# A change to a kernel

A Trainium2 kernel in Tile for eight cores. Each change is traced through the code before it is run; then its result is given, and at the end why.

## The inputs

From the reference program:

~~~python
kernel_name = 'mk_rec_standalone_d1_rec_r8_8570af'
_drawn_inputs = setup_float32
def setup_float32(seed: int=0):
    np.random.seed(seed)
    _w = jnp.asarray
    def _rec_inputs():
        import jax
        import jax.numpy as jnp
        _rk = jax.random.key(0)
        r_x = -0.000611745 + 1.00059 * jax.random.normal(jax.random.fold_in(_rk, 1), (512, 39, 32), jnp.float32)
        return r_x
    r_x = _rec_inputs()
    def _L0_rec_setup():
        import jax, jax.numpy as jnp
        import numpy as np
        LAYER_SIZE = [200, 200, 200]
        SPLIT_HALF = True
        key = jax.random.key(0)
        ks = jax.random.split(key, 8)
        B, F0, D = (256, 39, 32)
        field_nums = [F0]
        for i, s in enumerate(LAYER_SIZE):
            field_nums.append(s // 2 if SPLIT_HALF and i != len(LAYER_SIZE) - 1 else s)
        inp = {'x': jax.random.normal(ks[0], (B, F0, D), dtype=jnp.float32)}
        for i, s in enumerate(LAYER_SIZE):
            fan_in = field_nums[i] * F0
            scale = float(np.sqrt(6.0 / (fan_in + s)))
            inp[f'W{i}'] = jax.random.uniform(ks[1 + i], (fan_in, s), dtype=jnp.float32, minval=-scale, maxval=scale)
            inp[f'b{i}'] = jnp.zeros((s,), dtype=jnp.float32)
        return inp
    _L0_rec_all = _L0_rec_setup()
    _L0_rec_in = {k: v for k, v in _L0_rec_all.items() if k in ('W0', 'W1', 'W2', 'b0', 'b1', 'b2')}
    del _L0_rec_all
    return {'r_x': r_x, 'L0_rec_W0': _L0_rec_in['W0'], 'L0_rec_W1': _L0_rec_in['W1'], 'L0_rec_W2': _L0_rec_in['W2'], 'L0_rec_b0': _L0_rec_in['b0'], 'L0_rec_b1': _L0_rec_in['b1'], 'L0_rec_b2': _L0_rec_in['b2']}
def setup_float32(seed=0):
    import zlib
    import numpy as np
    out = dict(_drawn_inputs(seed))
    spreads = {'L0_rec_b0': (0.0, 0.1), 'L0_rec_b1': (0.0, 0.1), 'L0_rec_b2': (0.0, 0.1)}
    factors = {}
    for name, (base, spread) in spreads.items():
        noise = np.random.default_rng([zlib.crc32(name.encode()), seed]).standard_normal(out[name].shape)
        drawn = base * np.exp(spread * noise) if base else spread * noise
        out[name] = jnp.asarray(drawn.astype(out[name].dtype))
    for name, factor in factors.items():
        out[name] = (out[name] * factor).astype(out[name].dtype)
    return out
def setup_inputs():
    return {k: jnp.asarray(v).astype(jnp.bfloat16) for k, v in setup_float32(0).items()}
~~~

## The kernel

This version passes the check below.

~~~python
from contextlib import ExitStack
import ml_dtypes
import numpy as np
import concourse.bass as bass
from concourse import mybir
from concourse.masks import make_identity
BF = mybir.dt.bfloat16
F32 = mybir.dt.float32
MUL = mybir.AluOpType.mult
ADD = mybir.AluOpType.add
RELU = mybir.ActivationFunctionType.Relu
COPY = mybir.ActivationFunctionType.Copy
ET = mybir.EngineType
NB = 64
T = 512
NG = 4
F = 39
SUB = T // 128
NWARM = 16
LEAD = 10
NH = 5
def input_shard_spec():
    return {"r_x": (("core_a", "core_b", "hbm"), None, None)}
def l0_tables():
    lab = [c // 2 if c % 2 == 0 else 7 + c // 2 for c in range(13)]
    sel = np.zeros((117, 7, 117), np.float32)
    msk = np.zeros((117, 13), np.float32)
    idx = np.zeros((117, 9), np.uint32)
    for p in range(117):
        k, m = divmod(p, F)
        pi = lab[m % 13]
        for t in range(7):
            ina = t <= pi <= t + 6
            c = 2 * t if ina else (2 * t + 1 if t < 6 else 2 * pi + 1)
            n = 13 * k + c
            sel[n, t, p] = 1.0
            same = lab[c] == pi
            if t < 6:
                msk[p, t if ina else 6 + t] = 0.5 if same else 1.0
            else:
                msk[p, 12] = 0.0 if same else 1.0
                idx[p, 0] = m * F + n
                idx[p, 1] = n * F + m
            idx[p, 2 + t] = n * NG + 3
    return sel.reshape(117, 7 * 117).astype(ml_dtypes.bfloat16), msk, idx
def kernel(tc, ins, outs):
    nc = tc.nc
    x, out = ins["r_x"], outs[0]
    W = [ins["L0_rec_W0"], ins["L0_rec_W1"], ins["L0_rec_W2"]]
    B = [ins["L0_rec_b0"], ins["L0_rec_b1"], ins["L0_rec_b2"]]
    NT_ = NB * 32
    xd = nc.dram_tensor("xd", [40, NT_], BF)
    xr = xd[0:F, :].rearrange("m (g t) -> (m g) t", t=T)
    hd = [[nc.dram_tensor(f"hd{l}_{g}", [100, T], BF) for g in range(NG)] for l in range(2)]
    sel_np, msk_np, idx_np = l0_tables()
    selc = nc.inline_tensor(sel_np, "selc")
    idxc = nc.inline_tensor(idx_np, "idxc")
    mskc = nc.inline_tensor(msk_np, "mskc")
    SP, AC, PL = nc.sync, nc.scalar, nc.gpsimd
    with ExitStack() as es:
        con = es.enter_context(tc.tile_pool(name="con", bufs=1))
        zp = es.enter_context(tc.tile_pool(name="zp", bufs=7))
        z0p = es.enter_context(tc.tile_pool(name="z0p", bufs=14))
        wk = es.enter_context(tc.tile_pool(name="wk", bufs=4))
        pa = es.enter_context(tc.tile_pool(name="pa", bufs=4, space=bass.MemoryType.PSUM))
        pt = es.enter_context(tc.tile_pool(name="pt", bufs=3, space=bass.MemoryType.PSUM))
        po = es.enter_context(tc.tile_pool(name="po", bufs=1, space=bass.MemoryType.PSUM))
        ident = con.tile([128, 128], BF, name="ident")
        ones4 = con.tile([128, 188], BF, name="ones4")
        sel = con.tile([117, 7 * 117], BF, name="sel")
        msk = con.tile([117, 13], F32, name="msk")
        idx = con.tile([117, 9], mybir.dt.uint32, name="idx")
        XB = con.tile([117, 7, T], BF, name="XB")
        XA = con.tile([117, NT_], BF, name="XA")
        X = con.tile([128, 10, NT_], BF, name="X")
        XR = con.tile([64, NT_], BF, name="XR")
        WN = con.tile([117, 12, 200], BF, name="WN")
        WT = con.tile([117, 12, 200], BF, name="WT")
        WE = con.tile([117, 6, 200], BF, name="WE")
        GN = con.tile([117, 200], BF, name="GN")
        GT = con.tile([117, 200], BF, name="GT")
        gscr = con.tile([1, 1], BF, name="gscr")
        warm = con.tile([128, 256], BF, name="warm")
        W0 = con.tile([128, 7, 200], BF, name="W0")
        WL = [con.tile([128, 10, 3, 200], BF, name=f"WL{l}") for l in range(2)]
        WR = [con.tile([128, 200], BF, name=f"WR{l}") for l in range(2)]
        H = [con.tile([128, 3, T], BF, name=f"H{i}") for i in range(NH)]
        H9 = [con.tile([128, 3, T], BF, name=f"H9_{i}") for i in range(NH)]
        HR = [con.tile([64, T], BF, name=f"HR{i}") for i in range(NH)]
        zr = [con.tile([128, T], BF, name=f"zr{i}") for i in range(2)]
        zb = [con.tile([128, T], BF, name=f"zb{g}") for g in range(NG)]
        osum = po.tile([128, 400], F32, name="osum")
        mine = con.tile([64, 400], BF, name="mine")
        every = con.tile([64, 8, 400], BF, name="every")
        mine2 = con.tile([16, 200], BF, name="mine2")
        every2 = con.tile([16, 8, 200], BF, name="every2")
        es.enter_context(tc.manual_schedule(engines={ET.PE, ET.DVE, ET.Activation, ET.SP, ET.Pool}))
        def load_xa(g, eng):
            for mm in range(3):
                eng.dma_start(XA[F * mm:F * mm + F, g * T:(g + 1) * T].rearrange("m (b d) -> m b d", d=32),
                              x[g * T // 32:(g + 1) * T // 32].rearrange("b m d -> m b d"))
        w0 = W[0].rearrange("(m k c) o -> k m c o", k=3, c=13)
        w0t = W[0].rearrange("(k c m) o -> k m c o", k=3, c=13)
        CH = ((0, 6), (6, 12))
        def load_wn(eng):
            for k in range(3):
                eng.dma_start(WN[F * k:F * k + F, :, :], w0[k, :, 0:12, :])
        def load_wt(ch, eng):
            c0, c1 = CH[ch]
            for k in range(3):
                eng.dma_start(WT[F * k:F * k + F, c0:c1, :], w0t[k, :, c0:c1, :])
        def gather(out_ap, src, col):
            PL.indirect_dma_start(out_ap, None, src, bass.IndirectOffsetOnAxis(ap=idx[:, col:col + 1], axis=0))
        load_xa(0, SP)
        AC.dma_start(sel[:, 0:234], selc[:, 0:234])
        AC.dma_start(idx[:], idxc[:, :])
        AC.dma_start(sel[:, 234:], selc[:, 234:])
        load_wn(SP)
        AC.dma_start(msk[:], mskc[:, :])
        AC.dma_start(W0[117:118, 0, :], B[0].rearrange("(a o) -> a o", a=1))
        nc.vector.memset(warm[:], 1.0)
        for g in range(NG):
            nc.vector.memset(zb[g][96:128, :], 1.0)
        junk = wk.tile([128, 1], BF, name="junk")
        nc.scalar.activation(junk[:], warm[:, 0:1], COPY)
        def warm_pe(k):
            for _ in range(k):
                nc.tensor.matmul(osum[:, 0:256], warm[:, 0:128], warm[:], start=True, stop=True)
        warm_pe(NWARM)
        make_identity(nc, ident[:])
        PL.memset(ones4[:], 0.0)
        for c in range(4):
            PL.memset(ones4[32 * c:32 * c + 32, 60 + c:61 + c], 1.0)
        load_wt(0, SP)
        load_xa(1, SP)
        load_wt(1, SP)
        SP.dma_start(xd[0:F, :].rearrange("m (b d) -> m b d", d=32), x.rearrange("b m d -> m b d"))
        for k in range(3):
            SP.dma_start(XA[F * k:F * k + F, 2 * T:], xd[0:F, 2 * T:])
        gather(GN[:], W[0][:, :], 0)
        gather(GT[:], W[0][:, :], 1)
        PL.memset(XR[32:64, :], 1.0)
        for i in range(2):
            nc.vector.memset(WR[i][:], 0.0)
            nc.vector.memset(zr[i][64:128, :], 0.0)
        for i in range(NH):
            PL.memset(HR[i][32:64, :], 1.0)
        def bc(ap, n, reps):
            return ap.rearrange("c (o t) -> o c t", o=1).to_broadcast([n, ap.shape[0], ap.shape[1]])
        def rep(ap, n):
            return ap.rearrange("c (o t) -> c o t", o=1).to_broadcast([ap.shape[0], n, ap.shape[1]])
        def load_X(t0, t1, eng):
            for g in range(4):
                eng.dma_start(X[32 * g:32 * g + 32, 0:9, t0:t1], bc(xd[g:36:4, t0:t1], 32, 9))
            eng.dma_start(X[0:96, 9, t0:t1], rep(xd[36:39, t0:t1], 32))
            eng.dma_start(X[96:128, 9, t0:t1], xd[0:32, t0:t1])
            eng.dma_start(XR[0:39, t0:t1], xd[0:F, t0:t1])
            eng.dma_start(XR[39:60, t0:t1],
                          xd[32:39, t0:t1].rearrange("c (o t) -> o c t", o=1).to_broadcast([3, 7, t1 - t0]))
        def load_W(l, eng, step):
            w = W[l + 1]
            for j0 in range(0, 9, step):
                for g in range(4):
                    eng.dma_start(
                        WL[l][32 * g:32 * g + 32, j0:j0 + step, :, :],
                        w.rearrange("(m n) o -> m n o", n=100)[4 * j0 + g:4 * (j0 + step):4, 0:96, :]
                        .rearrange("j (q i) o -> q j (i o)", i=3))
            eng.dma_start(
                WL[l][0:96, 9, :, :],
                w.rearrange("(m n) o -> m n o", n=100)[36:39, 0:96, :].rearrange("m (q i) o -> m q (i o)", i=3))
            eng.dma_start(
                WL[l][96:128, 9, :, :],
                w.rearrange("(m n) o -> m n o", n=100)[0:32, 96:99, :].rearrange("m i o -> m (i o)"))
            eng.dma_start(WR[l][0:39, :], w.rearrange("(m n) o -> m n o", n=100)[:, 99, :])
            eng.dma_start(WR[l][39:60, :], w.rearrange("(m n) o -> n m o", n=100)[96:99, 32:39, :])
            eng.dma_start(WR[l][60:61, :], B[l + 1].rearrange("(a o) -> a o", a=1))
        load_X(0, T, SP)
        load_W(0, SP, 9)
        def gate(ap):
            PL.tensor_copy(gscr[:], ap)
        after = {(0, 2): lambda: load_X(T, 2 * T, PL), (1, 0): lambda: load_W(1, PL, 9),
                 (1, 1): lambda: load_X(2 * T, 3 * T, PL), (2, 0): lambda: load_X(3 * T, 4 * T, PL)}
        first = [True]
        zc = [0]
        def accs():
            return [pa.tile([128, 2, 200], F32, name="acc", tag="acc") for _ in range(SUB // 2)]
        def mm4(acc, ztile, K, wap, k, nk):
            for s in range(SUB):
                nc.tensor.matmul(
                    acc[s // 2][:, s % 2, :], ztile[0:K, s * 128:(s + 1) * 128], wap,
                    start=(k == 0 and s % 2 == 0), stop=(k == nk - 1), skip_group_check=True)
        hcnt = [0]
        hcur = {}
        def relu(l, g, acc):
            rr = []
            last = l == 2 and g == NG - 1
            for a in range(SUB // 2):
                r = wk.tile([128, 2, 200], BF, name="r", tag="r")
                if last and a == 1:
                    nc.scalar.activation(r[:, 0, :], acc[a][:, 0, :], RELU)
                    nc.vector.tensor_scalar_max(r[:, 1, :], acc[a][:, 1, :], 0.0)
                else:
                    nc.scalar.activation(r[:], acc[a][:], RELU)
                rr.append(r)
            return rr
        def finish(l, g, rr, last):
            if l < 2:
                tp = pt.tile([128, T], BF, name="tp", tag="tp")
                for s in range(SUB):
                    nc.tensor.transpose(tp[0:100, s * 128:(s + 1) * 128], rr[s // 2][:, s % 2, 0:100], ident[:])
                ht = wk.tile([128, T], BF, name="ht", tag="ht")
                nc.scalar.activation(ht[0:100, :], tp[0:100, :], COPY)
                h = hd[l][g]
                SP.dma_start(h[:, :], ht[0:100, :])
            if (l, g) in after:
                gate(rr[0][0:1, 0, 0:1])
                after[(l, g)]()
            lo, w = (100, 100) if l < 2 else (0, 200)
            if last:
                osum2 = pt.tile([128, 200], F32, name="osum2", tag="tp")
                for s in range(SUB):
                    nc.tensor.matmul(osum2[:], ones4[:, 60 - 4 * s:188 - 4 * s], rr[s // 2][:, s % 2, :],
                                     start=(s == 0), stop=(s == SUB - 1))
                return osum2
            for s in range(SUB):
                gs = g * SUB + s
                nc.tensor.matmul(
                    osum[:, 100 * l:100 * l + w], ones4[:, 60 - 4 * gs:188 - 4 * gs],
                    rr[s // 2][:, s % 2, lo:200], start=first[0],
                    stop=(l == 2 and g == NG - 2 and s == SUB - 1), skip_group_check=True)
                first[0] = False
            if l == 2 and g == NG - 2:
                gather1()
            if l < 2:
                b = hcnt[0] % NH
                hcnt[0] += 1
                for r in range(4):
                    SP.dma_start(H[b][32 * r:32 * r + 32, :, :], h[0:96, :].rearrange("(q i) t -> q i t", i=3))
                SP.dma_start(H9[b][96:128, :, :], bc(h[96:99, :], 32, 3))
                SP.dma_start(HR[b][0:39, :], h[99:100, :].to_broadcast([39, T]))
                SP.dma_start(HR[b][39:60, :], rep(h[96:99, :], 7))
                hcur[(l, g)] = b
        TO = (6, 0, 1, 2, 3, 4, 5)
        seq = [(g, t) for g in range(2) for t in TO] + [(g, t) for g in range(2, 4) for t in range(7)]
        zs, half = {}, {}
        def za(k):
            for _ in range(k):
                n = len(half)
                if n == 28:
                    return
                g, t = seq[n]
                if g == 3:
                    half[(g, t)] = XB[:, t, :]
                    continue
                ps = pt.tile([128, T], F32, name="ps", tag="tp")
                nc.tensor.matmul(ps[0:117, :], sel[:, 117 * t:117 * t + 117], XA[0:117, g * T:(g + 1) * T],
                                 start=True, stop=True)
                if n % 3 > 0 if n < 14 else n % 2:
                    xb = wk.tile([128, T], BF, name="xb", tag="xb")
                    nc.scalar.activation(xb[0:117, :], ps[0:117, :], COPY)
                    ps = xb
                half[(g, t)] = ps
        def zm(k):
            for _ in range(k):
                n = len(zs)
                if n == 28:
                    return
                g, t = seq[n]
                z = zb[g] if t == 0 else z0p.tile([128, T], BF, name="z0", tag="z0")
                (PL if n % 3 == 2 and n < 14 else nc.vector).tensor_tensor(
                    z[0:117, :], XA[0:117, g * T:(g + 1) * T], half[(g, t)][0:117, :], MUL)
                zs[(g, t)] = z
        def fold_add(ch):
            c0, c1 = CH[ch]
            nc.vector.tensor_tensor(WN[:, c0:c1, :], WN[:, c0:c1, :], WT[:, c0:c1, :], ADD)
        def fold_scale(ch):
            for t in range(3 * ch, 3 * ch + 3):
                nc.scalar.activation(WE[:, t, :], WN[:, 2 * t, :], COPY, scale=msk[:, t:t + 1])
        def fold_comb(ch):
            for t in range(3 * ch, 3 * ch + 3):
                nc.vector.scalar_tensor_tensor(
                    W0[0:117, t, :], WN[:, 2 * t + 1, :], msk[:, 6 + t:7 + t], WE[:, t, :], MUL, ADD)
        def fold6():
            nc.vector.scalar_tensor_tensor(W0[0:117, 6, :], GN[:], msk[:, 12:13], GT[:], MUL, ADD)
        pend = []
        def flush():
            return finish(*pend.pop(0)) if pend else None
        def allgather(dst, src):
            with tc.collective(replica_groups=[list(range(8))], shared_outs=[dst[:]], sems=1) as cc:
                (recv,) = cc.sems
                inc = cc.remote_dma_broadcast_einops(dst[:], src[:], remote_sem=recv, repeat="R p f -> S p R f")
                cc.wait_inc(recv, inc, acquire=[dst[:]])
        o3 = out.rearrange("(r p) f -> p r f", r=8)
        def gather1():
            nc.scalar.activation(mine[:], osum[0:64, :], COPY)
            allgather(every, mine)
            SP.dma_start(o3[:, :, 0:200], every[:, :, 0:200])
            SP.dma_start(o3[0:48, :, 200:400], every[0:48, :, 200:400])
        def layer(l, g):
            acc = accs()
            t0 = g * T
            b = hcur[(l - 1, g)]
            for j in range(10):
                z = zp.tile([128, 3, T], BF, name="z", tag="z")
                for p0, p1, hh in ((0, 128, H),) if j < 9 else ((0, 96, H), (96, 128, H9)):
                    nc.vector.tensor_tensor(
                        z[p0:p1], X[p0:p1, j:j + 1, t0:t0 + T].to_broadcast([p1 - p0, 3, T]), hh[b][p0:p1], MUL)
                for i in range(3):
                    mm4(acc, z[:, i, :], 128, WL[l - 1][:, j, i, :], 3 * j + i, 31)
                if j == 0:
                    flush()
            z = zr[zc[0] % 2]
            zc[0] += 1
            nc.vector.tensor_tensor(z[0:64, :], XR[0:64, t0:t0 + T], HR[b][0:64, :], MUL)
            mm4(acc, z, 128, WR[l - 1][:, :], 30, 31)
            pend.append((l, g, relu(l, g, acc), l == 2 and g == NG - 1))
        acc, cnt = {}, {}
        def lm(g, c):
            if g not in acc:
                acc[g], cnt[g] = accs(), 0
            K = 118 if c == 0 else 117
            mm4(acc[g], zs[(g, c)], K, W0[0:K, c, :], cnt[g], 7)
            cnt[g] += 1
            if cnt[g] == 7:
                pend.append((0, g, relu(0, g, acc[g]), False))
        for n in range(6):
            za(1)
            warm_pe(1)
            zm(1)
            if n == 3:
                fold6()
        fold_add(0)
        fold_scale(0)
        za(1)
        lm(0, 6)
        warm_pe(2)
        za(1)
        zm(1)
        fold_comb(0)
        zm(1)
        fold_add(1)
        mo = [(0, 0), (0, 1), (0, 2), (1, 6), (1, 0), (1, 1), (1, 2)] + [(g, c) for g in range(2) for c in range(3, 6)]
        mo += [(g, c) for g in range(2, 4) for c in range(7)]
        for n, (g, c) in enumerate(mo):
            lm(g, c)
            za(1)
            if n == 0:
                fold_scale(1)
            if n == 2:
                fold_comb(1)
            zm(1)
            if n == 4:
                for t in range(7):
                    gather(XB[:, t, :], xr, 2 + t)
            if (g, c) in ((1, 4), (2, 2), (3, 2)):
                flush()
        order = [(1, 0), (1, 1), (2, 0), (1, 2), (2, 1), (1, 3), (2, 2), (2, 3)]
        for l, g in order:
            layer(l, g)
        osum2 = flush()
        nc.vector.tensor_copy(mine2[:], osum2[0:16, :])
        allgather(every2, mine2)
        SP.dma_start(o3[48:64, :, 200:400], every2[:])
~~~

## The check

Each version is built for the chip and then run in the instruction-level simulator with its race detector on. The run must end, and the outputs must be finite and agree with the reference within bounds. A version can fail by a data race, a semaphore race, a deadlock, NaN or inf, wrong values, a read of memory that it has not written, or a refusal by the build. The simulator fills memory that was never written with NaN and refuses most reads of bytes that still belong to an earlier tile. Tile gives a tile its slot at its first write; tiles of one tag take their slots in the order in which the code first writes them, while other ready work may be reordered; a deadlock over slots is found when the kernel is built.

## Change 1, to the kernel above

~~~diff
--- before.py
+++ after.py
@@ -25,7 +25,7 @@
     lab = [c // 2 if c % 2 == 0 else 7 + c // 2 for c in range(13)]
     sel = np.zeros((117, 7, 117), np.float32)
     msk = np.zeros((117, 13), np.float32)
-    idx = np.zeros((117, 9), np.uint32)
+    idx = np.zeros((117, 2), np.uint32)
     for p in range(117):
         k, m = divmod(p, F)
         pi = lab[m % 13]
@@ -41,7 +41,6 @@
                 msk[p, 12] = 0.0 if same else 1.0
                 idx[p, 0] = m * F + n
                 idx[p, 1] = n * F + m
-            idx[p, 2 + t] = n * NG + 3
     return sel.reshape(117, 7 * 117).astype(ml_dtypes.bfloat16), msk, idx
 def kernel(tc, ins, outs):
     nc = tc.nc
@@ -50,7 +49,6 @@
     B = [ins["L0_rec_b0"], ins["L0_rec_b1"], ins["L0_rec_b2"]]
     NT_ = NB * 32
     xd = nc.dram_tensor("xd", [40, NT_], BF)
-    xr = xd[0:F, :].rearrange("m (g t) -> (m g) t", t=T)
     hd = [[nc.dram_tensor(f"hd{l}_{g}", [100, T], BF) for g in range(NG)] for l in range(2)]
     sel_np, msk_np, idx_np = l0_tables()
     selc = nc.inline_tensor(sel_np, "selc")
@@ -69,8 +67,7 @@
         ones4 = con.tile([128, 188], BF, name="ones4")
         sel = con.tile([117, 7 * 117], BF, name="sel")
         msk = con.tile([117, 13], F32, name="msk")
-        idx = con.tile([117, 9], mybir.dt.uint32, name="idx")
-        XB = con.tile([117, 7, T], BF, name="XB")
+        idx = con.tile([117, 2], mybir.dt.uint32, name="idx")
         XA = con.tile([117, NT_], BF, name="XA")
         X = con.tile([128, 10, NT_], BF, name="X")
         XR = con.tile([64, NT_], BF, name="XR")
@@ -135,16 +132,9 @@
         load_xa(1, SP)
         load_wt(1, SP)
         SP.dma_start(xd[0:F, :].rearrange("m (b d) -> m b d", d=32), x.rearrange("b m d -> m b d"))
-        for k in range(3):
-            SP.dma_start(XA[F * k:F * k + F, 2 * T:], xd[0:F, 2 * T:])
+        PL.memset(XR[32:64, :], 1.0)
         gather(GN[:], W[0][:, :], 0)
         gather(GT[:], W[0][:, :], 1)
-        PL.memset(XR[32:64, :], 1.0)
-        for i in range(2):
-            nc.vector.memset(WR[i][:], 0.0)
-            nc.vector.memset(zr[i][64:128, :], 0.0)
-        for i in range(NH):
-            PL.memset(HR[i][32:64, :], 1.0)
         def bc(ap, n, reps):
             return ap.rearrange("c (o t) -> o c t", o=1).to_broadcast([n, ap.shape[0], ap.shape[1]])
         def rep(ap, n):
@@ -161,6 +151,9 @@
             w = W[l + 1]
             for j0 in range(0, 9, step):
                 for g in range(4):
+                    if l == 0 and g == 3:
+                        for k in range(3):
+                            eng.dma_start(XA[F * k:F * k + F, 2 * T:], xd[0:F, 2 * T:])
                     eng.dma_start(
                         WL[l][32 * g:32 * g + 32, j0:j0 + step, :, :],
                         w.rearrange("(m n) o -> m n o", n=100)[4 * j0 + g:4 * (j0 + step):4, 0:96, :]
@@ -174,8 +167,8 @@
             eng.dma_start(WR[l][0:39, :], w.rearrange("(m n) o -> m n o", n=100)[:, 99, :])
             eng.dma_start(WR[l][39:60, :], w.rearrange("(m n) o -> n m o", n=100)[96:99, 32:39, :])
             eng.dma_start(WR[l][60:61, :], B[l + 1].rearrange("(a o) -> a o", a=1))
+        load_W(0, SP, 9)
         load_X(0, T, SP)
-        load_W(0, SP, 9)
         def gate(ap):
             PL.tensor_copy(gscr[:], ap)
         after = {(0, 2): lambda: load_X(T, 2 * T, PL), (1, 0): lambda: load_W(1, PL, 9),
@@ -240,7 +233,7 @@
                 SP.dma_start(HR[b][0:39, :], h[99:100, :].to_broadcast([39, T]))
                 SP.dma_start(HR[b][39:60, :], rep(h[96:99, :], 7))
                 hcur[(l, g)] = b
-        TO = (6, 0, 1, 2, 3, 4, 5)
+        TO = (0, 1, 2, 6, 3, 4, 5)
         seq = [(g, t) for g in range(2) for t in TO] + [(g, t) for g in range(2, 4) for t in range(7)]
         zs, half = {}, {}
         def za(k):
@@ -249,9 +242,6 @@
                 if n == 28:
                     return
                 g, t = seq[n]
-                if g == 3:
-                    half[(g, t)] = XB[:, t, :]
-                    continue
                 ps = pt.tile([128, T], F32, name="ps", tag="tp")
                 nc.tensor.matmul(ps[0:117, :], sel[:, 117 * t:117 * t + 117], XA[0:117, g * T:(g + 1) * T],
                                  start=True, stop=True)
@@ -327,19 +317,16 @@
             za(1)
             warm_pe(1)
             zm(1)
-            if n == 3:
-                fold6()
         fold_add(0)
         fold_scale(0)
         za(1)
-        lm(0, 6)
-        warm_pe(2)
+        warm_pe(3)
         za(1)
         zm(1)
         fold_comb(0)
         zm(1)
         fold_add(1)
-        mo = [(0, 0), (0, 1), (0, 2), (1, 6), (1, 0), (1, 1), (1, 2)] + [(g, c) for g in range(2) for c in range(3, 6)]
+        mo = [(g, c) for g in range(2) for c in range(3)] + [(g, c) for g in range(2) for c in (6, 3, 4, 5)]
         mo += [(g, c) for g in range(2, 4) for c in range(7)]
         for n, (g, c) in enumerate(mo):
             lm(g, c)
@@ -348,10 +335,11 @@
                 fold_scale(1)
             if n == 2:
                 fold_comb(1)
+                fold6()
             zm(1)
-            if n == 4:
-                for t in range(7):
-                    gather(XB[:, t, :], xr, 2 + t)
+            if n == 9:
+                for i in range(NH):
+                    PL.memset(HR[i][32:64, :], 1.0)
             if (g, c) in ((1, 4), (2, 2), (3, 2)):
                 flush()
         order = [(1, 0), (1, 1), (2, 0), (1, 2), (2, 1), (1, 3), (2, 2), (2, 3)]
~~~

### Trace

1. The diff, hunk by hunk.
 - `idx_np` goes from nine columns to two, and `idx[p, 2 + t]` goes.
 - `xr` goes; tile `idx` becomes [117, 2]; `XB` (7·512·2 = 7168 bytes per partition) goes.
 - The reload of `XA[:, 2T:]` leaves the SP preamble. `PL.memset(XR[32:64, :], 1.0)` moves ahead of the gathers. The loop with the `WR[i][:]` and `zr[i][64:128, :]` memsets is deleted, as is the `HR` memset loop.
 - `load_W` gains the `XA` reload under `l == 0 and g == 3`.
 - `load_W(0, SP, 9)` now comes before `load_X(0, T, SP)`.
 - `TO` becomes (0, 1, 2, 6, 3, 4, 5).
 - `za` loses its `g == 3` shortcut, so it takes seven more `tp` tiles.
 - `fold6` and `lm(0, 6)` leave the prologue; `warm_pe(2)` becomes 3; `mo` is rebuilt.
 - `fold6` goes to trip n == 2; the XB gathers at n == 4 go; the `HR` memsets come back at n == 9.

2. Indices. The remaining gathers use columns 0 and 1 of `idx`, written when t == 6 for every p in `l0_tables`. No remaining line uses `xr`, `XB` or a column from 2 up. The DMA `idx[:]` from `idxc[:, :]` is [117, 2] on both sides. SBUF shrinks. Closed.

3. Is `XA[:, 2T:]` still written before it is read? `load_W(0, SP, 9)` has the single trip j0 = 0; at g = 3 it issues three DMAs into rows 0:39, 39:78 and 78:117. `load_W(1, PL, 9)` fails `l == 0`. The source `xd[0:F]` is written by an earlier DMA. The Trainium skill's DMA page says that issue order does not order completion, so a wait is needed; both accesses are to named tensors and Tile tracks such read-after-write pairs. The first reader is `za` with g = 2, later in the code. Closed.

4. `mo` by hand. n = 0..5 is (0,0),(0,1),(0,2),(1,0),(1,1),(1,2); n = 6..9 is (0,6),(0,3),(0,4),(0,5); n = 10..13 is (1,6),(1,3),(1,4),(1,5); n = 14..27 are groups 2 and 3. That is 28 products, seven per group. The prologue makes eight `z`: 6 + 1 + 1, seq entries 0..7, the last being (1,0). Trip 3 uses (1,0), present. Trip 4 uses (1,1), seq 8, made in trip 0. Trip 6 uses (0,6), seq 3. Trip 14 uses (2,0), seq 14, made in trip 6. Every `zs` key exists in time.

5. Weights. `lm` with c = 0..2 needs `fold_comb(0)`, before the loop. `fold6` and `fold_comb(1)` are in trip 2; c = 6 is first used in trip 6, c = 3 in trip 7. `WE` for chunk 1 is scaled in trip 0 and `fold_add(1)` precedes it. Bias row 117 of `W0[:, 0]` is still loaded by DMA and read only with K = 118, and `zb` rows 96:128 are still set to 1.0. Closed.

6. Do the slots hold? `z0` has 14 slots and six tiles per group (t = 0 uses `zb`). z0 tile 14 is (2,3), seq 17, made in trip 9; it takes the slot of (0,1), consumed in trip 1. Tile 17 is (2,6), seq 20, trip 12, the fourth reuse, and four `z0` tiles are consumed by trip 5. Tile 20 is (3,3), seq 24, trip 16, the seventh reuse, and seven are consumed by trip 8. Closed. `tp`: each trip makes one `ps` and multiplies it in the same trip, so the three slots turn over; the prologue is at most one ahead. `acc`: two tiles for group 0 and two for group 1 fill four; group 2 starts in trip 14, after group 0's `relu` in trip 9. The flushes fall at trips 12, 16 and 23 and find (0,0), (0,1) and (0,2), so the four `r` slots suffice.

7. Can the Pool product take a PSUM operand? The Trainium skill's PSUM page bars GpSimd from PSUM. Pool multiplies n = 2, 5, 8, 11; for n < 14 the copy to `xb` is taken when n % 3 > 0, and all four give 2. They read SBUF. The group 3 entries are n ≥ 21, on VectorE, which may read one PSUM input. Closed.

8. `HR`. The memsets of `HR[i][32:64, :]` are in trip 9; the first DMA into `HR` is in `finish(0, 0)`, flushed in trip 12. The ones land first in code order and the DMAs cover rows 32:60 afterwards; rows 60:64 stay 1.0. `XR[32:64]` is likewise set before `load_X` writes rows 0:60. Both therefore have rows 0:64 fully written. Closed.

9. Who now writes `zr[i][64:128, :]`? Before, only `nc.vector.memset(zr[i][64:128, :], 0.0)`. The changed code has one remaining writer: `nc.vector.tensor_tensor(z[0:64, :], XR[0:64, t0:t0 + T], HR[b][0:64, :], MUL)` in `layer`, with `z = zr[zc[0] % 2]`. It covers partitions 0..63. Rows 64..127 of both tiles have no writer.

10. Who now writes `WR[l]`? `load_W` writes rows 0:39, 39:60 and 60:61, so 0..60. The removed `nc.vector.memset(WR[i][:], 0.0)` was the only writer of rows 61..127.

11. Does the reader avoid those rows? `layer` carries no edit; the offsets of the hunks on either side of it agree (249→242, with three lines fewer, then 327→317). It still calls `mm4(acc, z, 128, WR[l - 1][:, :], 30, 31)`. With K = 128, `mm4` takes `ztile[0:128, ...]` as the stationary operand and all 128 rows of `WR` as the moving one. On the first call, `layer(1, 0)`, zc = 0, so `zr[0]` rows 64..127 and `WR[0]` rows 61..127 enter the contraction.

12. Could a zero on one side mask the other? Rows 61..63 of `zr` are 1.0 times 1.0 = 1.0, against `WR` rows never written; rows 64..127 are unwritten on both sides. Nothing is zero there, and NaN times anything finite is NaN anyway. The tiles come from `con` with `bufs=1` under separate names, so the bytes are never-written memory, not another tile's remainder. No wait depended on the deleted memsets except that read, which now has no producer for those rows.

13. Does anything stop earlier? `load_W(0)` before `load_X(0, T)` touches disjoint tiles; `gate` and `after` are untouched; the collectives are untouched. Steps 2 to 8 leave layer 0 intact, so execution reaches `layer(1, 0)`.

14. Weighing. The one fault found is certain on every schedule: the last contraction of `layer(1, 0)`, and of every later layer, reads partitions that no instruction writes. With the NaN fill, the accumulators for layers 1 and 2 would become NaN directly after, so a report as NaN is the close alternative. The read of never-written memory comes first and is the cause. The forecast is a failure by reading unwritten SBUF in the `zr`/`WR` product.

Verdict before the run: it reads memory that it has not written, or goes out of bounds (chance of passing: 2 in 100).

### Result

The version read memory that it had not written, or went out of bounds.

~~~text
concourse.bass_interp.WorkerFailure: Worker process crashed during simulation: 1 (exit code 1), 2 (exit code 1), 3 (exit code 1), 4 (exit code 1), 5 (exit code 1), 6 (exit code 1), 7 (exit code 1), 8 (exit code 1)
Worker 1 raised RuntimeError: Attempt to read data for sbuf tensor zr0_150 (id: 41) accessed memory that's partially uninitialized
(The other workers' errors are in this exception's `raised`, and on stderr.)
~~~

## Trying a fix

Steps 9 to 11 found it: `zr0` is `zr[0]`, and the partially uninitialized part is its rows 64..127, read by `mm4` with K = 128 in `layer(1, 0)`. The same deletion leaves rows 61..127 of both `WR` tiles unwritten, so both memsets return.

~~~diff
--- before.py
+++ after.py
@@ -136,4 +136,7 @@
         gather(GN[:], W[0][:, :], 0)
         gather(GT[:], W[0][:, :], 1)
+        for i in range(2):
+            nc.vector.memset(WR[i][:], 0.0)
+            nc.vector.memset(zr[i][64:128, :], 0.0)
         def bc(ap, n, reps):
             return ap.rearrange("c (o t) -> o c t", o=1).to_broadcast([n, ap.shape[0], ap.shape[1]])
~~~

Both `zr` tiles then have rows 64..127 at zero, and both `WR` tiles are zero before `load_W` fills rows 0..60. Rows 61..63 of the product are 1.0 times 0.0. The memsets stand ahead of `load_W(0, SP, 9)`, so the loads wait for them and no cycle arises; no space is added. The remaining risk is a fault in the reordered layer 0 or its slots, where the recount finds none. Chance of passing: 93 in 100.

The patched version passed the check.

The run confirms that with the two memsets back the version passes; it was not run on a chip. It tested neither alone, and the message named only `zr0`, so the `WR` half rests on the code. The patch cures the fault and gives up no part of the change except the deletion of that loop. By the code, K = 61 with `WR[l - 1][0:61, :]` would also avoid these rows.

## Why change 1 failed

The deciding rule, that a matmul may not read unwritten bytes, is the simulator's, shown by the message. Before the change the same loop protected these lines: it stood in the preamble ahead of `load_W`. A chip could give wrong values too (not run): by the code the matmul sums whatever those bytes hold into layers 1 and 2.

The trace in hindsight. Step 9 decided it, with step 11 supplying the reader; step 10 is sound in code though the message does not name its tensor. Three side claims are false. Step 6: "each trip makes one `ps`"; eight come from the prologue and twenty from trips 0 to 19, so `za` returns at once in trips 20 to 27. Step 6 again: "the prologue is at most one ahead"; after the eighth `za(1)` only six `zm` have run, so it is two ahead, still within three `tp` slots. Step 12: "No wait depended on the deleted memsets except that read"; the `load_W` DMAs into `WR[l]` rows 0 to 60 also overwrote memset rows and had to follow it. None alters the finding. The result settles the doubt in step 14: the refused read was reported, not NaN. The patched version's pass bears out that nothing else in the change fails the check.

To carry over. When a preamble block of memsets is moved or deleted, list each tile it padded and compare the partitions still written with the K of the matmul that reads it, for the stationary and the moving operand alike.
